# A change to a kernel

A Trainium2 kernel in raw Bass. Each change is traced through the code before it is run; then its result is given, and at the end why.

## The inputs

The reference program's inputs, by name, type and shape:

~~~text
L0_attn_hidden_states: float32 [4, 256, 512]
L0_attn_Wq: float32 [4096, 512]
L0_attn_bq: float32 [4096]
L0_attn_Wk: float32 [1024, 512]
L0_attn_bk: float32 [1024]
L0_attn_Wv: float32 [1024, 512]
L0_attn_bv: float32 [1024]
L0_attn_Wo: float32 [512, 4096]
L0_attn_M: float32 [8, 128, 128]
L0_attn_z: float32 [8, 128]
L0_ffn_W_base: float32 [512, 512]
L0_ffn_b_base: float32 [512]
L0_ffn_W_router: float32 [8, 512]
L0_ffn_A: float32 [8, 16, 512]
L0_ffn_B: float32 [8, 512, 16]
L1_attn_in_proj_w: float32 [18560, 512]
L1_attn_conv_w: float32 [10240, 1, 4]
L1_attn_conv_b: float32 [10240]
L1_attn_dt_bias: float32 [128]
L1_attn_A_log: float32 [128]
L1_attn_D: float32 [128]
L1_attn_norm_w: float32 [8192]
L1_attn_out_proj_w: float32 [512, 8192]
L1_ffn_W_up: float32 [512, 512]
L1_ffn_gate_w: float32 [4, 512]
L1_ffn_expert_bias: float32 [4]
L1_ffn_lora_A: float32 [4, 8, 512]
L1_ffn_lora_B: float32 [4, 512, 8]
~~~

## The kernel

This version passes the check below. Parts that the changes do not touch are left out, as marked.

~~~python
import concourse.bass as bass
import numpy as np
from concourse import mybir
from contextlib import ExitStack
F32 = mybir.dt.float32
F32R = mybir.dt.float32r
ALU = mybir.AluOpType
ACT = mybir.ActivationFunctionType
AX = mybir.AxisListType
P = 128
TOKENS, DIM = 1024, 512
NT = TOKENS // P
KT = DIM // P
HALF = 512
SEQS, CHUNKS = 4, 2
# ... lines 16 to 18 left out
SH, SP_, SG = 128, 64, 8
GH = SH // SG
UH = GH // 2
CT = UH * SP_ // P
INTER = SH * SP_
CONV_TILES = 2 + 2 * CT
PROJ_TILES = 2 + 4 * CT
TAPS = 4
PAR = CONV_TILES * (TAPS + 1) + 2 * 2 * CT
# ... lines 28 to 30 left out
UNIT = 2 * NT * UH + SEQS * UH
STEPS = 2 * NT
# ... lines 33 to 40 left out
def mixer_kernel(nc, x_in, wq, bq, wo, mt, z, ffn0, ffn1, w_in, w_dt, par, dt_bias, a_log, w_out, out):
    sems = []
    with ExitStack() as ctx:
# ... lines 44 to 49 left out
        bank = ctx.enter_context(nc.psum_tensor("bank", [P, 8, HALF], F32))
        ident = sb("ident", [P, P])
# ... lines 52 to 55 left out
        xdt = sb("xdt", [P, 2, UH * SP_])
        ssm_norm = Norm(nc, ctx, sems, "pn", x, ident, bank, xn=xdt)
        with ExitStack() as inner:
            n = Norm(nc, inner, sems, "e0n", x, ident, bank)
            w = ExpertWeights(nc, inner, sems, "e0", *ffn0, experts=8, rank=16)
            attention_sems = []
            attention_block(nc, attention_sems, x, xh, xl, ident, bank, x_in, wq, bq, wo, mt, z, w, n)
            experts_block(nc, sems, "e0", x, xh, xl, ident, bank, w, n, experts=8, rank=16, top2=True,
                          scaling=2.0, next_norm=ssm_norm, finished=attention_sems)
        with ExitStack() as inner:
            ssm_block(nc, inner, sems, ssm_norm, x_saved, ident, bank, x, xh, xl, xdt, w_bufs, w_in, w_dt, par, dt_bias,
                      a_log, w_out, ncs_dram, ecs_dram, units_dram, ffn1, out)
class Norm:
    def __init__(self, nc, ctx, sems, tag, x, ident, bank, xn=None):
        self.x, self.ident, self.bank = x, ident, bank
        def sb(name, shape, dt=F32):
            return ctx.enter_context(nc.sbuf_tensor(f"{tag}_{name}", shape, dt))
        def sem(name):
            return taken(nc, sems, (f"{tag}_{name}"))
# ... lines 75 to 87 left out
def rsqrt_vector(nc, dve, link, small, sd_ready, waits=1):
# ... lines 89 to 96 left out
    def link(ins):
        count[0] += 1
        ins.then_inc(n.chain, 1)
        dve.wait_ge(n.chain, count[0])
# ... lines 101 to 106 left out
        last = nc.vector.bn_aggr(n.mv[:, t, :], n.stats[:, t, :])
# ... lines 108 to 110 left out
    link(nc.vector.scalar_tensor_tensor(out=n.small[:, 4, :], in0=n.mv[:, :, 0], scalar=-1.0,
                                        in1=n.small[:, 5, :], op0=ALU.mult, op1=ALU.mult))
# ... lines 113 to 137 left out
def norm_tensor(nc, pe, n, after=None):
    for t in range(NT):
# ... lines 140 to 142 left out
        for k in range(KT):
            last = nc.tensor.transpose(n.bank[:, t % 2, k * P:(k + 1) * P], n.xn[:, t % 2, k * P:(k + 1) * P],
                                       n.ident[:])
# ... lines 146 to 148 left out
def three_pass(nc, out, ah, al, bh, bl, first, last):
    nc.tensor.matmul(out, ah, bh, start=first, stop=False)
    nc.tensor.matmul(out, ah, bl, start=False, stop=False)
    return nc.tensor.matmul(out, al, bh, start=False, stop=last)
def attention_block(nc, sems, x, xh, xl, ident, bank, x_in, wq, bq, wo, mt, z, next_weights, next_norm):
    with ExitStack() as ctx:
        def sb(name, shape, dt=F32):
            return ctx.enter_context(nc.sbuf_tensor("a_" + name, shape, dt))
        def sem(name):
            return taken(nc, sems, ("a_" + name))
        n = Norm(nc, ctx, sems, "a", x, ident, bank)
# ... lines 160 to 200 left out
        with nc.Block() as block:
            @block.sync
            def _(sp):
# ... lines 204 to 207 left out
                with nc.allow_non_contiguous_dma("first query head's bias of each group"):
# ... lines 209 to 220 left out
            def _(pool):
                nc.gpsimd.memset(ident[:], 1.0).then_inc(zeroed, 1)
                pool.wait_ge(zeroed, 1)
                nc.gpsimd.affine_select(out=ident[:], in_=ident[:], compare_op=ALU.is_equal, fill=0.0, base=0,
# ... lines 225 to 284 left out
            def _(dve):
                count = [0]
                def link(ins):
                    count[0] += 1
                    ins.then_inc(chain, 1)
                    dve.wait_ge(chain, count[0])
# ... lines 291 to 304 left out
                for i in range(1, AH + 2):
# ... lines 306 to 313 left out
                    if i <= AH:
# ... lines 315 to 321 left out
                        first = (h % 2) * NT
                        link(nc.vector.tensor_scalar(rden[:, h % 2, :], bank[:, 5, first:first + NT], DEN_EPS, None,
# ... lines 324 to 402 left out
def experts_block(nc, sems, tag, x, xh, xl, ident, bank, w, n, *, experts, rank, top2, scaling, split_low=False,
# ... lines 404 to 406 left out
    with ExitStack() as ctx:
        def sb(name, shape, dt=F32):
            return ctx.enter_context(nc.sbuf_tensor(f"{tag}_{name}", shape, dt))
        def sem(name):
            return taken(nc, sems, (f"{tag}_{name}"))
# ... lines 412 to 433 left out
        with nc.Block() as block:
# ... lines 435 to 471 left out
                def link(ins):
                    count[0] += 1
                    ins.then_inc(chain, 1)
                    dve.wait_ge(chain, count[0])
# ... lines 476 to 532 left out
            def _(pe):
# ... lines 534 to 557 left out
                for hf in range(2):
                    pe.wait_ge(hw_ready, (hf + 1) * NT // 2)
                    for q in range(NT // 2):
                        last = nc.tensor.transpose(bank[0:ER, hf, q * P:(q + 1) * P], hw[:, hf * NT // 2 + q, :],
                                                   ident[:])
# ... lines 563 to 573 left out
        last = three_pass(nc, bank[:, 2 * (j % 2) + hf, :], w_h[:, j % 2, k, :], w_l[:, j % 2, k, :],
                          xh[:, k, cols], xl[:, k, cols], k == 0, k == KT - 1)
    return last
def ssm_block(nc, ctx, sems, n, x_saved, ident, bank, acc, xh, xl, xdt, w_bufs, w_in, w_dt, par, dt_bias, a_log, w_out,
# ... lines 578 to 580 left out
    def sem(name):
        return taken(nc, sems, ("m_" + name))
    CW = UH * P
    XW = UH * SP_
    CONV_PAR = CONV_TILES * (TAPS + 1)
    par_all = sb("par_all", [P, SG, PAR])
    par_conv = sb("par_conv", [P, CONV_PAR])
    par_dn = sb("par_dn", [P, PAR - CONV_PAR])
# ... lines 589 to 592 left out
    mt = sb("mt", [P, ROW_BUFS, UH, P])
# ... lines 594 to 617 left out
    with ExitStack() as earlier:
        xc = earlier.enter_context(nc.sbuf_tensor("m_xc", [P, 2, CT, TOKENS], F32))
        gate = earlier.enter_context(nc.sbuf_tensor("m_gate", [P, 2, CT, TOKENS], F32))
# ... lines 621 to 625 left out
    positive, abs_exp, recip, square = (xc[:, 1, i, :] for i in range(CT))
    series, dt_cm, adt, ncs = (gate[:, 1, i, :] for i in range(CT))
# ... lines 628 to 636 left out
    wa_h, wb_h, b_h = weight_parts(xh[:].rearrange("p k t -> p (k t)"))
    wa_l, wb_l, b_l = weight_parts(xl[:].rearrange("p k t -> p (k t)"))
    hwt_h = z_h[0:ER, :, :, :].rearrange("p a c l -> p a (c l)")
    hwt_l = z_l[0:ER, :, :, :].rearrange("p a c l -> p a (c l)")
    xn = wo_raw
    spare = w_raw[:].rearrange("p a k c -> p (a k c)")
    used = [0]
    def small_part(size):
        used[0] += size
        return spare[:, used[0] - size:used[0]]
    hl = small_part(NT * (ER + E_N)).rearrange("p (t c) -> p t c", t=NT)
    hw = small_part(NT * ER).rearrange("p (t c) -> p t c", t=NT)
    sel = small_part(3 * NT * E_N).rearrange("p (i t e) -> p i t e", i=3, t=NT)
    best = small_part(2 * NT).rearrange("p (i t) -> p i t", i=2)
    rank_of = small_part(E_N)
    bias_sb = small_part(E_N)
    csmall = small_part(6 * NT).rearrange("p (i t) -> p i t", i=6)
    dt_loaded = sem("dt_loaded")
    bias_loaded = sem("bias_loaded")
    dt_hi = sem("dt_hi")
    dt_split = sem("dt_split")
    dt_mm = sem("dt_mm")
    ones_ready = sem("ones_ready")
    a_ready = sem("a_ready")
    abs_ready = sem("abs_ready")
    e_ready = sem("e_ready")
    positive_ready = sem("positive_ready")
    chain = sem("chain")
    dt_ready = sem("dt_ready")
    ncs_ready = sem("ncs_ready")
# ... lines 667 to 672 stand in the diff
    ecs_stored = sem("ecs_stored")
    units_stored = sem("units_stored")
    acc_zeroed = sem("acc_zeroed")
    sq_zeroed = sem("sq_zeroed")
    par_loaded = sem("par_loaded")
    pool_built = sem("pool_built")
    conv_par_ready = sem("conv_par_ready")
    dn_par_ready = sem("dn_par_ready")
    w_loaded = [sem(f"w_loaded{i}") for i in range(W_BUFS)]
    w_hi = sem("w_hi")
    w_split = sem("w_split")
    wo_loaded = [sem(f"wo_loaded{i}") for i in range(WO_BUFS)]
    wo_hi = sem("wo_hi")
    wo_split = sem("wo_split")
    rows_loaded = [sem(f"rows_loaded{i}") for i in range(ROW_BUFS)]
    e_loaded = [sem(f"e_loaded{i}") for i in range(2)]
    unit_loaded = [sem(f"unit_loaded{i}") for i in range(2)]
    load_begun = sem("load_begun")
    proj_done = sem("proj_done")
    first_tap = sem("first_tap")
    conv_done = sem("conv_done")
    silu_done = sem("silu_done")
    gate_done = sem("gate_done")
    clamped = sem("clamped")
    decay_ready = sem("decay_ready")
    mt_ready = sem("mt_ready")
    cb_first_done = sem("cb_first_done")
    cb_last_done = sem("cb_last_done")
    cb_ready = sem("cb_ready")
    cb_across_done = sem("cb_across_done")
# ... lines 703 to 771 left out
    def own(kind):
        return kind != "lead"
    def ahead(kind, s):
        return kind != "last" if s >= STEPS else kind != "lead"
    def behind(kind, s):
        return kind != "lead" and (s >= 0 or kind != "first")
    def has_tile(kind, m):
        return kind != "last" if m >= LEAD else kind != "lead"
# ... lines 780 to 790 left out
    def spread(values):
        return values.unsqueeze(2).to_broadcast([P, UH, SP_])
# ... lines 793 to 796 left out
    def run(step, prepare):
        for s in range(NT, STEPS):
            prepare(s)
            step(-1, s, "lead")
        for g in range(SG):
            kind = "first" if g == 0 else "last" if g == SG - 1 else "middle"
            for s in range(STEPS):
                step(g, s, kind)
    with nc.Block() as block:
        @block.sync
        def _(sp):
# ... lines 808 to 836 left out
            def load_unit(g, half):
                sp.dma_start(unit[:, half, :], unit_parts[g, half]).then_inc(unit_loaded[half], 16)
# ... lines 839 to 859 left out
            sp.dma_start(par_all[:], par).then_inc(par_loaded, 16)
# ... lines 861 to 866 left out
            def prepare(s):
                if s == 12:
                    sp.wait_ge(ncs_ready, 1)
                    sp.dma_start(ncs_dram.rearrange("t h s -> h t s"),
                                 ncs.rearrange("p (t s) -> p t s", t=NT)).then_inc(ncs_stored, 16)
                if s == 13:
                    sp.wait_ge(ncs_stored, 16)
                    for row in range(ROW_BUFS):
                        load_rows(0, row)
                if s == 14:
                    sp.wait_ge(exps_ready, 1)
                    sp.dma_start(ecs_dram, ecs[:].rearrange("p a b -> p (a b)")).then_inc(ecs_stored, 16)
                    sp.wait_ge(packed_ready, 3)
                    sp.dma_start(units_dram.rearrange("u p c -> p u c"), packed).then_inc(units_stored, 16)
                    sp.wait_ge(ecs_stored, 16)
                    load_e(0, 1)
                    load_e(0, 3)
                    sp.wait_ge(units_stored, 16)
            def step(g, s, kind):
# ... lines 886 to 894 left out
                if own(kind) and ahead(kind, s + ROW_BUFS):
# ... lines 896 to 898 left out
                    if has_tile(kind, m) and has_tile(kind, m + 5):
                        sp.wait_ge(w_split, tile_at(g, m + 2))
                        sp.sem_inc(load_begun, 1)
                        load_tile(g, m + 5)
                if s % 2 == 1 and own(kind) and ahead(kind, s + 4):
                    sp.wait_ge(y_ready, at(g, s))
                    load_e(g, s + 4)
                if own(kind) and t == 3 and (half == 0 or kind != "last"):
                    sp.wait_ge(xdt_ready, at(g, NT * half))
                    load_unit(g + half, 1 - half)
            run(step, prepare)
            for t in range(NT):
                sp.wait_ge(added, t + 1)
                sp.dma_start(out[t], acc[:, t, :]).then_inc(stored, 16)
            sp.wait_ge(stored, 16 * NT)
        @block.gpsimd
        def _(pool):
            nc.gpsimd.memset(ones[:], 1.0)
            nc.gpsimd.memset(causal[:], 1.0).then_inc(pool_built, 1)
            pool.wait_ge(pool_built, 1)
            nc.gpsimd.affine_select(out=causal[:], in_=causal[:], compare_op=ALU.is_ge, fill=0.0, base=0,
                                    pattern=[[1, P]], channel_multiplier=-1).then_inc(pool_built, 1)
            nc.gpsimd.memset(ones_row, 1.0).then_inc(ones_ready, 1)
            nc.gpsimd.memset(sq_acc[:], 0.0).then_inc(sq_zeroed, 1)
            pool.wait_ge(sq_zeroed, 1)
            pool.wait_ge(dt_hi, 1)
            nc.gpsimd.tensor_tensor(dt_l, dt_raw.rearrange("p (k h) -> p k h", k=KT), f(dt_h),
                                    ALU.subtract).then_inc(dt_split, 1)
            def prepare(s):
                if s == NT:
                    w_low(-1, LEAD)
                    w_low(-1, LEAD + 1)
                if s == STEPS - 1:
                    pool.wait_ge(units_stored, 16)
                    nc.gpsimd.memset(acc[:], 0.0).then_inc(acc_zeroed, 1)
            def w_low(g, m):
                pool.wait_ge(w_hi, tile_at(g, m))
                nc.gpsimd.tensor_tensor(w_l[:, m % 2, :, :], w_raw[:, m % W_BUFS, :, :],
                                        f(w_h[:, m % 2, :, :]), ALU.subtract).then_inc(w_split, 1)
            def to_chunk_end(g, s):
                g, s = g + s // STEPS, s % STEPS
                half, t = divmod(s, NT)
                pool.wait_ge(xdt_ready, at(g, s))
                pool.wait_ge(unit_loaded[half], (g + 1) * 16)
                pool.wait_ge(off_done, pair(g, s - 2))
                first = 2 * NT * UH + t // CHUNKS * UH
                nc.gpsimd.tensor_tensor(xdd[:].rearrange("p (h c) -> p h c", h=UH),
                                        xdt[:, s % 2, :].rearrange("p (h c) -> p h c", h=UH),
                                        spread(unit[:, half, first:first + UH]), ALU.mult).then_inc(xdd_ready, 1)
            def step(g, s, kind):
                t = s % NT
                for m in EARLY[s] + LATE[s]:
                    if has_tile(kind, m) and has_tile(kind, m + 2):
                        w_low(g, m + 2)
                if own(kind):
                    pool.wait_ge(zh_ready, at(g, s))
                    nc.gpsimd.tensor_tensor(z_l[:, s % 2, :, :], zg[:], f(z_h[:, s % 2, :, :]),
                                            ALU.subtract).then_inc(zl_ready, 1)
                    pool.wait_ge(sq_ready, at(g, s))
                    nc.gpsimd.tensor_tensor(ysq[:, 0:2, :], ysq[:, 0:2, :], ysq[:, 2:4, :],
                                            ALU.add).then_inc(sq_pair, 1)
                    pool.wait_ge(sq_pair, g * STEPS + (s + 1))
                    nc.gpsimd.tensor_tensor(sq_acc[:, t, :], sq_acc[:, t, :], ysq[:, 0, :],
                                            ALU.add).then_inc(sq_first, 1)
                    pool.wait_ge(sq_first, g * STEPS + (s + 1))
                    nc.gpsimd.tensor_tensor(sq_acc[:, t, :], sq_acc[:, t, :], ysq[:, 1, :],
                                            ALU.add).then_inc(sq_summed, 1)
                if s % 2 == 1 and ahead(kind, s + 1):
# ... lines 967 to 990 left out
            run(step, prepare)
# ... lines 992 to 997 left out
        def _(act):
# ... lines 999 to 1001 left out
            def evict(g, m):
# ... lines 1003 to 1006 left out
                if is_conv[n]:
                    act.wait_ge(conv_par_ready, g + (2 if n >= LEAD else 1))
                    act.wait_ge(z_ready if ORDER[n] < 2 else y_ready, at(g, free))
                    w = conv_par(m)
                    nc.scalar.activation(dst, src, ACT.Identity, bias=par_conv[:, w + TAPS:w + TAPS + 1],
                                         scale=par_conv[:, w + TAPS - 1:w + TAPS]).then_inc(first_tap, 1)
# ... lines 1013 to 1022 left out
            def decay(g, s):
                g, s = g + s // STEPS, s % STEPS
                half, t = divmod(s, NT)
                act.wait_ge(rows_loaded[s % ROW_BUFS], (g * (STEPS // ROW_BUFS) + (s // ROW_BUFS + 1)) * 16)
                act.wait_ge(unit_loaded[half], (g + 1) * 16)
                for h in range(UH):
                    own_row = unit[:, half, NT * UH + t * UH + h:NT * UH + t * UH + h + 1]
                    last = nc.scalar.activation(mt[:, s % ROW_BUFS, h, :], mt[:, s % ROW_BUFS, h, :], ACT.Relu,
                                                bias=own_row)
                last.then_inc(clamped, 1)
                act.wait_ge(clamped, at(g, s))
                slot = mt[:, s % ROW_BUFS, :, :]
                nc.scalar.activation(slot, slot, ACT.Exp, scale=-1.0).then_inc(decay_ready, 1)
# ... lines 1036 to 1042 left out
            def weights_high(t):
                if t == 1:
                    act.wait_ge(dt_loaded, 16)
                    nc.scalar.activation(dt_h, dt_raw.rearrange("p (k h) -> p k h", k=KT), ACT.Copy).then_inc(dt_hi, 1)
                if t in (3, 5):
                    w_high(-1, LEAD + t // 4)
            norm_scalar(nc, act, n, xh, after=weights_high)
            def prepare(s):
                if s == NT:
                    act.wait_ge(bias_loaded, 32)
                    nc.scalar.activation(a_pos[:], alog[:], ACT.Exp).then_inc(a_ready, 1)
                    act.wait_ge(dt_mm, 1)
                    pre = bank[:, 4:6, :].rearrange("p a c -> p (a c)")
                    nc.scalar.activation(abs_exp, pre, ACT.Abs, bias=bias[:, 0:1]).then_inc(abs_ready, 1)
                    act.wait_ge(abs_ready, 1)
                    nc.scalar.activation(abs_exp, abs_exp, ACT.Exp, scale=-1.0).then_inc(e_ready, 1)
                    nc.scalar.activation(positive, pre, ACT.Relu, bias=bias[:, 0:1]).then_inc(positive_ready, 1)
                if s == 13:
                    act.wait_ge(ncs_ready, 1)
                    v = ncs.rearrange("p (b c s) -> p b c s", b=SEQS, c=CHUNKS)
                    nc.scalar.activation(ecs[:], v[:, :, 1, :], ACT.Exp, scale=-1.0)
                    for b in range(SEQS):
                        last = nc.scalar.activation(end[:, b, :], v[:, b, 0, :], ACT.Exp, bias=neg_last[:, b:b + 1])
                    last.then_inc(exps_ready, 1)
            def step(g, s, kind):
                half, t = divmod(s, NT)
                for m in EARLY[s]:
                    if has_tile(kind, m):
                        evict(g, m)
                        if has_tile(kind, m + 2):
                            w_high(g, m + 2)
# ... lines 1074 to 1080 stand in the diff
                if s == STEPS - 1 and kind != "last":
                    act.wait_ge(cb_across_done, g + 2)
# ... lines 1083 to 1088 stand in the diff
                for m in LATE[s]:
                    if has_tile(kind, m):
                        evict(g, m)
                        w_high(g, m + 2)
                if own(kind):
                    act.wait_ge(y_ready, at(g, s))
                    act.wait_ge(sq_summed, at(g, s - 1))
                    nc.scalar.activation(ysq[:], y[:], ACT.Square).then_inc(sq_ready, 1)
                    act.wait_ge(z_ready, at(g, s))
                    act.wait_ge(out_done, at(g, s - 2))
                    nc.scalar.activation(z_h[:, s % 2, :, :], zg[:], ACT.Copy).then_inc(zh_ready, 1)
                for m in LATE[s]:
                    if has_tile(kind, m):
                        silu(g, m)
                if kind == "last" and s == NT + 1:
                    act.wait_ge(ew_loaded, 80)
                    act.wait_ge(ew_padded, 1)
                    act.wait_ge(proj_done, tile_at(LAST, LEAD - 1))
                    nc.scalar.activation(wa_h, wa_raw, ACT.Copy).then_inc(ew_hi, 1)
                if kind == "last" and s in (NT + 2, NT + 3):
                    ks = slice(2 * (s % 2), 2 * (s % 2) + 2)
                    nc.scalar.activation(wb_h[:, ks, :], wb_raw[:, ks, :], ACT.Copy).then_inc(ew_hi, 1)
                if kind == "last" and s == NT + 4:
                    nc.scalar.activation(b_h, b_raw, ACT.Copy).then_inc(ew_hi, 1)
                if kind == "last" and s == STEPS - 2:
                    act.wait_ge(crs_ready, 1)
                    for t in range(HT):
                        nc.scalar.activation(acc[:, t, :], acc[:, t, :], ACT.Identity,
                                             scale=csmall[:, 5, t:t + 1]).then_inc(scaled, 1)
            def root_of_sums(hf):
                act.wait_ge(cvar_ready, hf + 1)
# ... lines 1120 to 1135 left out
                nc.scalar.activation(hwt_h[:, hf, :], bank[0:ER, hf, :], ACT.Copy).then_inc(hwt_hi, 1)
            run(step, prepare)
            root_of_variance(0)
            high(0)
            root_of_sums(1)
            high(1)
            read_a(0)
            high(2)
            read_a(1)
            high(3)
            read_a(2)
            read_a(3)
            root_of_variance(1)
            lora_high(0)
            high(4)
            high(5)
            read_a(4)
            high(6)
            read_a(5)
            high(7)
            read_a(6)
            read_a(7)
            lora_high(1)
        @block.vector
        def _(dve):
            count = [0]
            def link(ins):
                count[0] += 1
                ins.then_inc(chain, 1)
                dve.wait_ge(chain, count[0])
            def term(k):
# ... lines 1167 to 1175 stand in the diff
                    link(nc.vector.reciprocal(recip, recip))
# ... lines 1177 to 1185 stand in the diff
                    nc.vector.scalar_tensor_tensor(out=dt_cm, in0=series, scalar=2.0, in1=positive,
                                                   op0=ALU.mult, op1=ALU.add).then_inc(dt_ready, 1)
# ... lines 1188 to 1193 stand in the diff
                        last = nc.vector.tensor_tensor_scan(ncs[:, cols], ones_row, adt[:, cols], 0.0, ALU.mult, ALU.add)
# ... lines 1195 to 1200 stand in the diff
                    dve.wait_ge(dt_turned, 1)
                    nc.vector.tensor_copy(packed[:, :, 0:heads].rearrange("p u (t h) -> p t u h", t=NT),
                                          bank[:, 4:6, :].rearrange("p a (q u h) -> p (a q) u h", u=UNITS, h=UH)
                                          ).then_inc(packed_ready, 1)
                    dve.wait_ge(rest_turned, 1)
# ... lines 1206 to 1217 stand in the diff
                dst = place(m).rearrange("p (b l) -> p b l", b=SEQS)
                length = TOKENS // SEQS
                for back in range(1, TAPS):
                    w = conv_par(m) + TAPS - 1 - back
                    ins = nc.vector.scalar_tensor_tensor(
                        out=dst[:, :, back:], in0=src[:, :, 0:length - back], scalar=par_conv[:, w:w + 1],
                        in1=dst[:, :, back:], op0=ALU.mult, op1=ALU.add)
                    if back < TAPS - 1:
                        ins.then_inc(tap_chain, 1)
                        dve.wait_ge(tap_chain, (conv_at(g, m) - LEAD_CONVS - 1) * (TAPS - 2) + back)
                ins.then_inc(conv_done, 1)
            def add_out(g, s):
                dve.wait_ge(out_done, at(g, s))
                dve.wait_ge(acc_zeroed, 1)
                nc.vector.tensor_tensor(acc[:, s % NT, :], acc[:, s % NT, :], bank[:, 7, :],
                                        ALU.add).then_inc(acc_added, 1)
            def times_dt(g, s):
                g, s = g + s // STEPS, s % STEPS
                half, t = divmod(s, NT)
                dve.wait_ge(unit_loaded[half], (g + 1) * 16)
                dve.wait_ge(x_turned, at(g, s))
                dve.wait_ge(diag_done, at(g, s - 2))
                if s % 2 == 0:
                    dve.wait_ge(xdd_ready, pair(g, s - 2))
                nc.vector.tensor_tensor(xdt[:, s % 2, :].rearrange("p (h c) -> p h c", h=UH),
                                        bank[:, 6, :].rearrange("p (h c) -> p h c", h=UH),
                                        spread(unit[:, half, t * UH:(t + 1) * UH]), ALU.mult).then_inc(xdt_ready, 1)
            def wo_low(g, half, k):
                dve.wait_ge(wo_hi, wo_at(g, half, k))
                nw = 2 * CT + half * CT + k
                nc.vector.scalar_tensor_tensor(out=wo_l[:, k, :], in0=wo_raw[:, k % WO_BUFS, :],
                                               scalar=par_dn[:, nw:nw + 1], in1=f(wo_h[:, k, :]),
                                               op0=ALU.mult, op1=ALU.subtract).then_inc(wo_split, 1)
            def cb_evict(part):
                nc.vector.tensor_tensor(cb[:, part * CT:(part + 1) * CT, :],
                                        bank[:, 5, :].rearrange("p (b c) -> p b c", c=P),
                                        causal[:].unsqueeze(1).to_broadcast([P, CT, P]),
                                        ALU.mult).then_inc(cb_ready, 1)
            def mask(g, s):
                g, s = g + s // STEPS, s % STEPS
                dve.wait_ge(decay_ready, at(g, s))
                dve.wait_ge(cb_ready, g * 2 + (1 if s < CT else 2))
                slot = mt[:, s % ROW_BUFS, :, :]
                nc.vector.tensor_tensor(slot, slot, cb[:, s % NT, :].unsqueeze(1).to_broadcast([P, UH, P]),
                                        ALU.mult).then_inc(mt_ready, 1)
            def step(g, s, kind):
                half, t = divmod(s, NT)
                if behind(kind, s - 2):
# ... lines 1266 to 1275 stand in the diff
                    dve.wait_ge(dn_par_ready, g + 1)
                if s == STEPS - 1 and kind != "last":
                    dve.wait_ge(cb_last_done, g + 2)
                    cb_evict(1)
                if ahead(kind, s + 1) and s != STEPS - 1:
                    times_dt(g, s + 1)
                if own(kind) and t == 1:
                    for k in range(CT):
                        wo_low(g, half, k)
                for m in EARLY[s]:
                    if has_tile(kind, m) and is_conv[m % TILES]:
                        taps(g, m)
                if s == STEPS - 2 and kind != "last":
                    dve.wait_ge(cb_first_done, g + 2)
                    cb_evict(0)
                if own(kind):
                    if s % 2 == 1:
                        dve.wait_ge(off_done, pair(g, s))
                        dve.wait_ge(e_loaded[s // 2 % 2], (g * 4 + (s // 4 + 1)) * 32)
                        off = e[:, s // 2 % 2, :, :]
                        nc.vector.tensor_tensor(off, bank[:, 5, :].rearrange("p (c l) -> p c l", c=CT), off,
                                                ALU.mult).then_inc(off_ready, 1)
                    dve.wait_ge(diag_done, at(g, s))
                    dve.wait_ge(ecs_stored, 16)
                    dve.wait_ge(sq_ready, at(g, s - 1))
                    dve.wait_ge(z_ready, at(g, s - 1))
                    for ct in range(CT):
                        d = half * CT + ct
                        last = nc.vector.scalar_tensor_tensor(
                            out=y[:, ct, :], in0=xc[:, half, ct, t * P:(t + 1) * P], scalar=par_dn[:, d:d + 1],
                            in1=bank[:, 4, ct * P:(ct + 1) * P], op0=ALU.mult, op1=ALU.add)
                    if s % 2 == 1:
                        last.then_inc(dx_added, 1)
                        dve.wait_ge(dx_added, g * (STEPS // 2) + (s // 2 + 1))
                        dve.wait_ge(off_ready, pair(g, s))
                        last = nc.vector.tensor_tensor(y[:], y[:], off, ALU.add)
                    last.then_inc(y_ready, 1)
                    dve.wait_ge(y_ready, at(g, s))
                    dve.wait_ge(zl_ready, at(g, s - 1))
                    if t == 0:
# ... lines 1316 to 1327 stand in the diff
            def variance_of_sums(hf):
                tiles = slice(hf * HT, (hf + 1) * HT)
                dve.wait_ge(ssum_done, hf + 1)
                dve.wait_ge(w_split, tile_at(LAST, LEAD - 1))
                nc.vector.tensor_scalar(csmall[:, 0, tiles], bank[:, 3, tiles], 1.0 / INTER, SSM_EPS,
                                        ALU.mult, ALU.add).then_inc(cvar_ready, 1)
            def sums_to_scale(hf):
                tiles = slice(hf * HT, (hf + 1) * HT)
                rsqrt_vector(nc, dve, link, csmall[:, :, tiles], csd_ready, hf + 1)
                dve.sem_inc(crs_ready, 1)
            def statistics(t):
                dve.wait_ge(combined, t + 1)
                return n.statistics(nc, t)
            def variance(hf, last):
                link(last)
                for t in range(hf * HT, (hf + 1) * HT):
                    last = nc.vector.bn_aggr(n.mv[:, t, :], n.stats[:, t, :])
                link(last)
                tiles = slice(hf * HT, (hf + 1) * HT)
                nc.vector.tensor_scalar(n.small[:, 0, tiles], n.mv[:, tiles, 1], LN_EPS, None,
                                        ALU.add).then_inc(nvar_ready, 1)
            def variance_to_scale(hf):
                tiles = slice(hf * HT, (hf + 1) * HT)
                rsqrt_vector(nc, dve, link, n.small[:, :, tiles], nsd_ready, hf + 1)
                link(nc.vector.scalar_tensor_tensor(out=n.small[:, 4, tiles], in0=n.mv[:, tiles, 0], scalar=-1.0,
                                                    in1=n.small[:, 5, tiles], op0=ALU.mult, op1=ALU.mult))
            def normalise(t):
                if t >= HT:
                    dve.wait_ge(xn_turned, t - HT + 1)
                nc.vector.tensor_scalar(xn[:, t % HT, :], acc[:, t, :], n.small[:, 5, t:t + 1], n.small[:, 4, t:t + 1],
                                        ALU.mult, ALU.add).then_inc(xn_ready, 1)
# ... lines 1359 to 1396 left out
            run(step, prepare)
# ... lines 1398 to 1432 left out
        def _(pe):
# ... lines 1434 to 1444 left out
            def turn(g, s):
# ... lines 1446 to 1450 left out
                for ct in range(CT):
                    last = nc.tensor.transpose(bank[:, 6, ct * P:(ct + 1) * P], xc[:, half, ct, t * P:(t + 1) * P],
                                               ident[:])
                last.then_inc(x_turned, 1)
            def diag(g, s):
# ... lines 1456 to 1458 left out
                for h in range(UH):
# ... lines 1460 to 1472 left out
            def add_up(g, s):
                pe.wait_ge(zl_ready, at(g, s))
                pe.wait_ge(acc_added, at(g, s - 1))
                half, t = divmod(s, NT)
                if t == 0:
                    pe.wait_ge(wo_split, wo_at(g, half, CT - 1))
                for ct in range(CT):
                    last = three_pass(nc, bank[:, 7, :], z_h[:, s % 2, ct, :], z_l[:, s % 2, ct, :],
                                      wo_h[:, ct, :], wo_l[:, ct, :], ct == 0, ct == CT - 1)
                last.then_inc(out_done, 1)
            def dt_half(hf):
                cols = slice(hf * HALF, (hf + 1) * HALF)
                for k in range(KT):
                    last = three_pass(nc, bank[:, 4 + hf, :], dt_h[:, k, :], dt_l[:, k, :], xh[:, k, cols], xl[:, k, cols],
                                      k == 0, k == KT - 1)
                return last
            def first_half_of_dt(t):
                if t == 5:
                    pe.wait_ge(dt_split, 1)
                    pe.wait_ge(n.lo_ready, NT // 2)
                    dt_half(0)
            norm_tensor(nc, pe, n, first_half_of_dt)
            def prepare(s):
                if s == NT:
                    pe.wait_ge(n.lo_ready, NT)
                    dt_half(1).then_inc(dt_mm, 1)
                if s == 13:
                    pe.wait_ge(dt_ready, 1)
                    pe.wait_ge(positive_ready, 1)
                    for t in range(NT):
# ... lines 1503 to 1517 stand in the diff
                    cols = slice((part * CT + i) * P, (part * CT + i + 1) * P)
                    last = nc.tensor.matmul(bank[:, 5, i * P:(i + 1) * P], b_cm[:, cols], c_cm[:, cols],
                                            start=True, stop=True)
                return last
            def step(g, s, kind):
                if ahead(kind, s + 1) and s != STEPS - 1:
                    turn(g, s + 1)
                if own(kind):
                    diag(g, s)
                if s == STEPS - 2 and kind != "last":
                    pe.wait_ge(silu_done, conv_at(g, C_TILE))
                    pe.wait_ge(off_ready, pair(g, s - 1))
                    within(0).then_inc(cb_first_done, 1)
                if own(kind) and s % 2 == 1 and s != STEPS - 1:
                    across(g, s)
                todo = [m for m in PROJECTED[s] if has_tile(kind, m)]
                if s == STEPS - 1:
                    for m in todo:
                        project(g, m, 0)
                    if kind != "last":
                        pe.wait_ge(cb_ready, g * 2 + 4)
                    if own(kind):
                        across(g, s)
                    for m in todo:
                        project(g, m, 1)
                    if kind != "last":
                        pe.wait_ge(cb_across_ready, g + 2)
                        turn(g, s + 1)
                else:
                    for m in todo[:1]:
# ... lines 1548 to 1557 left out
                if s == STEPS - 2 and kind != "last":
# ... lines 1559 to 1561 left out
                    for b in range(SEQS):
                        first = b * CHUNKS * P
                        last = nc.tensor.matmul(bank[:, 6, b * P:(b + 1) * P], b_cm[:, first:first + P],
                                                c_cm[:, first + P:first + 2 * P], start=True, stop=True)
# ... lines 1566 to 1573 left out
            def turn_norm(t):
# ... lines 1575 to 1579 left out
                for k in range(KT):
                    last = nc.tensor.transpose(bank[:, turn_bank(t), k * P:(k + 1) * P],
                                               xn[:, t % HT, k * P:(k + 1) * P], ident[:])
# ... lines 1583 to 1603 left out
            def turn_lora(hf):
                pe.wait_ge(hw_ready, (hf + 1) * HT)
                pe.wait_ge(xn_lo, HT - 1 if hf == 0 else NT - 1)
                for q in range(HT):
                    last = nc.tensor.transpose(bank[0:ER, hf, q * P:(q + 1) * P], hw[:, hf * HT + q, :], ident[:])
# ... lines 1609 to 1615 left out
            run(step, prepare)
# ... lines 1617 to 1692 left out
~~~

## The check

Each version is built for the chip and then run in the instruction-level simulator with its race detector on. The run must end, and the outputs must be finite and agree with the reference within bounds. A version can fail by a data race, a semaphore race, a deadlock, NaN or inf, wrong values, a read of memory that it has not written, or a refusal by the build. The simulator fills memory that was never written with NaN and refuses most reads of bytes that still belong to an earlier tile.

## Change 1, to the kernel above

~~~diff
--- before.py
+++ after.py
@@ -667,6 +667,7 @@
     exps_ready = sem("exps_ready")
     dt_turned = sem("dt_turned")
     rest_turned = sem("rest_turned")
+    end_turned = sem("end_turned")
     packed_ready = sem("packed_ready")
     x_stored = sem("x_stored")
     ncs_stored = sem("ncs_stored")
@@ -1074,7 +1075,7 @@
                 if own(kind) and t == 1:
                     for k in range(CT):
                         wo_high(g, half, k)
-                if ahead(kind, s + 2):
+                if ahead(kind, s + 2) and not (kind == "lead" and s == STEPS - 1):
                     decay(g, s + 2)
                 if kind == "last" and s == STEPS - 3:
                     root_of_sums(0)
@@ -1083,6 +1084,8 @@
                     act.wait_ge(off_done, pair(g, s))
                     nc.scalar.activation(cb_across[:], bank[:, 6, :].rearrange("p (b s) -> p b s", b=SEQS),
                                          ACT.Copy).then_inc(cb_across_ready, 1)
+                if kind == "lead" and s == STEPS - 1:
+                    decay(g, s + 2)
                 for m in EARLY[s]:
                     if has_tile(kind, m) and is_conv[m % TILES]:
                         silu(g, m)
@@ -1167,9 +1170,14 @@
                 link(nc.vector.scalar_tensor_tensor(out=series, in0=series, scalar=1.0 / (2 * k + 1), in1=square,
                                                     op0=ALU.add, op1=ALU.mult))
             norm_vector(nc, dve, n, xh, xl)
-            def prepare(s):
+            def copy_conv_par(g):
+                nc.vector.tensor_copy(par_conv[:], par_all[:, bass.ds(g, 1), 0:CONV_PAR].rearrange(
+                    "p a b -> p (a b)")).then_inc(conv_par_ready, 1)
+                dve.wait_ge(conv_par_ready, g + 1)
+            def prepare_dt(s):
                 if s == NT:
                     dve.wait_ge(par_loaded, 16)
+                    copy_conv_par(0)
                     dve.wait_ge(pool_built, 2)
                     dve.wait_ge(e_ready, 1)
                     link(nc.vector.tensor_scalar(recip, abs_exp, 2.0, None, ALU.add))
@@ -1177,9 +1185,10 @@
                     link(nc.vector.tensor_tensor(abs_exp, abs_exp, recip, ALU.mult))
                     link(nc.vector.tensor_tensor(square, abs_exp, abs_exp, ALU.mult))
                 if s == 11:
-                    link(nc.vector.tensor_scalar(series, square, 1.0 / 13.0, None, ALU.mult))
-                    for k in range(5, 0, -1):
-                        term(k)
+                    term(4)
+                    term(3)
+                    term(2)
+                    term(1)
                     link(nc.vector.scalar_tensor_tensor(out=series, in0=series, scalar=1.0, in1=abs_exp,
                                                         op0=ALU.add, op1=ALU.mult))
                     dve.wait_ge(positive_ready, 1)
@@ -1188,6 +1197,11 @@
                     dve.wait_ge(dt_ready, 1)
                     dve.wait_ge(a_ready, 1)
                     link(nc.vector.tensor_scalar(adt, dt_cm, a_pos[:, 0:1], None, ALU.mult))
+            def prepare_late(s):
+                if s == 10:
+                    link(nc.vector.tensor_scalar(series, square, 1.0 / 13.0, None, ALU.mult))
+                    term(5)
+                if s == 12:
                     dve.wait_ge(ones_ready, 1)
                     for t in range(NT):
                         cols = slice(t * P, (t + 1) * P)
@@ -1195,6 +1209,7 @@
                     link(last)
                     v = ncs.rearrange("p (b c s) -> p b c s", b=SEQS, c=CHUNKS)
                     nc.vector.tensor_scalar(neg_last[:], v[:, :, 0, P - 1], -1.0, None, ALU.mult).then_inc(ncs_ready, 1)
+            def prepare_turned(s):
                 if s == 13:
                     heads = NT * UH
                     dve.wait_ge(x_stored, 16)
@@ -1206,12 +1221,18 @@
                     nc.vector.tensor_scalar(packed[:, :, heads:2 * heads].rearrange("p u (t h) -> p t u h", t=NT),
                                             bank[:, 6:8, :].rearrange("p a (q u h) -> p (a q) u h", u=UNITS, h=UH),
                                             -1.0, None, ALU.mult).then_inc(packed_ready, 1)
+                if s == 14:
+                    heads = NT * UH
+                    dve.wait_ge(end_turned, 1)
                     nc.vector.tensor_copy(packed[:, :, 2 * heads:].rearrange("p u (b h) -> p b u h", b=SEQS),
                                           bank[:, 4, :].rearrange("p (b u h) -> p b u h", u=UNITS, h=UH)
                                           ).then_inc(packed_ready, 1)
                     dve.wait_ge(packed_ready, 3)
                     nc.vector.tensor_copy(unit[:, 0, :], packed[:, 0, :]).then_inc(unit_loaded[0], 16)
                     dve.wait_ge(unit_loaded[0], 16)
+            def prepare(s):
+                prepare_dt(s)
+                prepare_turned(s)
             def taps(g, m):
                 dve.wait_ge(first_tap, conv_at(g, m))
                 src = both(m).rearrange("p a (b l) -> p (a b) l", b=2)
@@ -1266,10 +1287,8 @@
                     add_out(g, s - 2)
                 if kind == "last" and s == STEPS - 3:
                     variance_of_sums(0)
-                if s == NT and kind != "last":
-                    nc.vector.tensor_copy(par_conv[:], par_all[:, bass.ds(g + 1, 1), 0:CONV_PAR].rearrange(
-                        "p a b -> p (a b)")).then_inc(conv_par_ready, 1)
-                    dve.wait_ge(conv_par_ready, g + 2)
+                if s == NT and kind in ("first", "middle"):
+                    copy_conv_par(g + 1)
                 if s == 0 and own(kind):
                     nc.vector.tensor_copy(par_dn[:], par_all[:, bass.ds(g, 1), CONV_PAR:PAR].rearrange(
                         "p a b -> p (a b)")).then_inc(dn_par_ready, 1)
@@ -1316,12 +1335,16 @@
                         dve.wait_ge(gate_done, gate_at(g, half * LEAD - 1))
                     nc.vector.tensor_tensor(zg[:], y[:], gate[:, half, :, t * P:(t + 1) * P],
                                             ALU.mult).then_inc(z_ready, 1)
+                if kind == "lead" and s == STEPS - 1:
+                    times_dt(g, s + 1)
                 if ahead(kind, s + 2):
                     mask(g, s + 2)
                 if kind == "last" and s == STEPS - 3:
                     sums_to_scale(0)
-                if s == STEPS - 1 and kind != "last":
+                if s == STEPS - 1 and kind in ("first", "middle"):
                     times_dt(g, s + 1)
+                if kind == "lead":
+                    prepare_late(s)
                 for m in LATE[s]:
                     if has_tile(kind, m):
                         taps(g, m)
@@ -1503,15 +1526,18 @@
                         last = nc.tensor.transpose(bank[:, 4 + t // 4, (t % 4) * P:(t % 4 + 1) * P],
                                                    dt_cm[:, t * P:(t + 1) * P], ident[:])
                     last.then_inc(dt_turned, 1)
+                    pe.wait_ge(ncs_ready, 1)
+                    for t in range(NT):
+                        last = nc.tensor.transpose(bank[:, 6 + t // 4, (t % 4) * P:(t % 4 + 1) * P],
+                                                   ncs[:, t * P:(t + 1) * P], ident[:])
+                    last.then_inc(rest_turned, 1)
+                if s == 14:
                     pe.wait_ge(exps_ready, 1)
-                    for t in range(NT):
-                        nc.tensor.transpose(bank[:, 6 + t // 4, (t % 4) * P:(t % 4 + 1) * P], ncs[:, t * P:(t + 1) * P],
-                                            ident[:])
-                    pe.wait_ge(packed_ready, 1)
+                    pe.wait_ge(packed_ready, 2)
                     for b in range(SEQS):
                         last = nc.tensor.transpose(bank[:, 4, b * P:(b + 1) * P], end[:, b, :], ident[:])
-                    last.then_inc(rest_turned, 1)
-                if s == 14:
+                    last.then_inc(end_turned, 1)
+                if s == 15:
                     pe.wait_ge(packed_ready, 3)
             def within(part):
                 for i in range(CT):
~~~

### Trace

1. The hunks in order.
   - Declarations: new semaphore `end_turned`.
   - ACT step, two hunks: for lead and s=15, `decay(g, s + 2)` moves behind the `cb_across` copy (bank 6, `mt`, `clamped`, `decay_ready`).
   - DVE: `copy_conv_par`; `prepare` becomes `prepare_dt`; the group 0 copy of `par_conv` moves to the start of prepare 8.
   - DVE series: the 1/13 seed and `term(5)` move to `prepare_late(10)`; terms 4 to 1 stay at 11.
   - DVE scan and `neg_last` move to `prepare_late(12)` (`ncs`, `ncs_ready`).
   - DVE packing: the third `packed` copy and the `unit` copy move to 14 behind `end_turned`; banks 4 to 7.
   - DVE step: the `par_conv` copy is limited to first and middle; lead s=15 does `times_dt` before `mask`; `prepare_late` precedes the LATE taps.
   - PE: `ncs` transposes wait `ncs_ready`; `end` transposes move to 14; the wait for `packed_ready` 3 moves to 15.

2. `conv_par_ready` counts. Prepare 8 copies g=0 and waits `g + 1` = 1. At g=0, s=8, `copy_conv_par(1)` waits 2; at g=6 `copy_conv_par(7)` waits 8. The removed lead trip copied `g + 1` = 0 and waited 1, so the total is still 8. ACT's `evict` for g=-1, n>=LEAD waits `g + 2` = 1, and `par_loaded` precedes the copy on DVE. This closes: same values, earlier producer.

3. Series. Does splitting the recurrence lose a factor? Order on DVE: square is linked at prepare 8; step 10 writes series = square/13 and runs `term(5)`; prepare 11 runs 4, 3, 2, 1, then the final combine. The old order was seed, 5, 4, 3, 2, 1. Every one of these goes through `link`, and `count[0]` increases by one per wait, so moving the calls leaves `chain` consistent. `taps` uses `tap_chain`, not `chain`.
   Can a tile overwrite the operands in between? `square` is xc half 1 and was already live from 8 to 11. `series` and `adt` are gate half 1, rows 0 and 2, now live from 10 and through step 12. `has_tile("lead", m)` allows only m >= LEAD. The placement table is left out, but rows 1 and 3 of the same half (`dt_cm`, `ncs`) already lived across steps 11 to 13, and `gate_at(g, half * LEAD - 1)` makes half 1 of gate depend on the tiles below LEAD. No printed line has a lead tile write them.

4. Scan at 12. Prepare 11 ends with the linked `adt`; `prepare_late(12)` waits `ones_ready`, scans, links the last scan and signals `ncs_ready`. Consumers are SP prepare 12, ACT prepare 13 and PE prepare 13.
   Does SP's earlier wait block DVE? SP prepare 12 waits `ncs_ready` while DVE must first pass the EARLY[12] taps, which need ACT `evict`, PE projection and weights. SP has finished step 11 by then, and `load_tile(g, m + 5)` runs at tile m's step. A tile evicted in EARLY[12] was loaded at m-5 or before, and `w_high(g, m + 2)` needs a load made at m-3. With 18 tiles for 16 steps those fall in earlier steps. `prepare_late` stands before the LATE[12] taps, and ACT's prepare 13 comes after its step 12, so no cycle shows.

5. Prepare 13 and banks 6 and 7. PE transposes `dt_cm` into banks 4 and 5 after `positive_ready`, then waits `ncs_ready` and writes banks 6 and 7, then `rest_turned`. DVE may be reading banks 4 and 5 at that moment. The Trainium skill's PSUM page makes collision a matter of bank × quadrant, and these banks are disjoint. DVE's second copy waits `rest_turned`, signalled on the last ncs transpose; PE matmuls complete in program order by the TensorE page. `exps_ready` is not needed for `ncs` itself, since `ncs_ready` covers the writes. Closed.

6. Prepare 14. PE waits `exps_ready` 1 (so `end` is written) and `packed_ready` 2, then writes bank 4 and signals `end_turned`. Does bank 4 still have a reader? The first copy reads 4:6 and the second 6:8; both precede count 2. DVE at 14 waits `end_turned`, copies, reaches 3, then copies into `unit` and adds 16 to `unit_loaded[0]`. All `packed_ready` increments come from DVE, in sequence. `heads` is assigned again in the new branch, so no unbound name arises.

7. PE now waits for 3 only at prepare 15, so step 14 runs without it. Which banks does step 14 touch? `within(0)` writes bank 5, and the across matmuls write bank 6. Their old readers were packed copies one and two, covered by the wait for 2. The third copy reads only `bank[:, 4, :]`. Projections use `2 * (j % 2) + hf`, banks 0 to 3. Bank 4's next writer is `diag` at g=0, s=0, after prepare 15. The possible collision closes on the wait for 3 there.
   If `end` shares space with `e`, `load_e` waits `packed_ready` 3; if with `cb`, `cb_evict(0)` waits a PE matmul issued after the end transposes.

8. Waiting circle at 14. ACT's `decay(-1, 16)` waits `unit_loaded[0]` 16 and `rows_loaded[0]` 16. The unit comes from DVE prepare 14, which waits PE prepare 14, which waits ACT prepare 13 and DVE prepare 13. Rows come from SP prepare 13, behind `ncs_stored`. SP prepare 14 waits `exps_ready` and `packed_ready` 3, neither of which needs SP's step 14. PE step 13 must finish before `end_turned`; its projection waits are left out, but prepare 13 already put DVE behind PE's step 12 the same way, with the two-deep bank ring freed by earlier evictions. Closed as far as the lines show.

9. Lead s=15. ACT: EARLY evictions, wait `cb_across_done` 1, copy bank 6, then `decay(-1, 17)`. The first condition excludes this case and the second includes it, so decay runs once; `clamped` reaches 18.
   PE: projections, `cb_ready` >= 2, more projections, `cb_across_ready` 1, `turn` into bank 6. DVE: `cb_evict(1)` gives 2, `times_dt` waits `x_turned` 17, then `mask` waits `decay_ready` 18.
   Does ACT wait on DVE's `mask` before its copy? No: the copy waits `cb_across_done` from PE step 14 and an `off_done` count for a pair before group 0. PE's `turn` needs that copy, not decay. `times_dt` stood before the LATE taps before, and still does. It writes `xdt`, while `mask` writes `mt` and reads `cb`; the swap shares no bytes. The unit read follows `unit_loaded[0]` >= 16. First and middle groups keep mask, then `times_dt`.

10. Pool at s=15 waits `units_stored` before clearing `acc`; SP stores after `packed_ready` 3, as before. Its `to_chunk_end` waits `xdt_ready` 17, now signalled before `mask`. This only relaxes the order. One more semaphore is taken; the total is not formable from the printed lines.

11. Weighing: no fault survives. The riskiest new access is PE's step 14 writing banks 5 and 6 before `packed_ready` 3; it closes on `pe.wait_ge(packed_ready, 2)`. The remaining doubt is SP's earlier stall in prepare 12 and the unseen tile tables. The forecast is a pass.

Verdict before the run: it passes the check (chance of passing: 88 in 100).

### Result

The version failed with a data race.

~~~text
RaceCondition: Single-core race (core 0)
WRITE(x) without proper synchronization with prior op READ(x) which is DVE instruction #297, but this WRITE is only synchronized with DVE instructions through #296.
Prior Instruction I-8286 : DVE TensorCopy out=[dt.float32@m_unit_set:[[320, 128], [1, 160]]] in=[dt.float32@x_set:[[4096, 128], [1, 160]]]  update:S[m_unit_loaded0]+=16
Current Instruction I-2914 :  PL Memset wait:S[m_units_stored]>=16 out=[dt.float32@x_set:[[4096, 128], [1, 4096]]] mode=Const constant=0  update:S[m_acc_zeroed]++1
~~~

## Trying a fix

The prior operation is `nc.vector.tensor_copy(unit[:, 0, :], packed[:, 0, :])`, DVE instruction #297, reading 160 columns of `x_set`; the current one is Pool's `nc.gpsimd.memset(acc[:], 0.0)` over all 4096 columns. So `packed` lies in the memory that `acc` clears. Pool waits only for `units_stored`. SP starts that store after `packed_ready` 3, which the third packing copy signals, #296 by the message's bound. The `unit` copy comes after that increment and SP never waits for it. The change moved the copy from prepare 13 to prepare 14; before, DVE signals from step 13 or later likely carried it to Pool. A repair must order the clear after the copy itself. A wait for `unit_loaded[0]` at 16 on Pool does so without delaying SP's store.

~~~diff
--- before.py
+++ after.py
@@ -932,4 +932,5 @@
                 if s == STEPS - 1:
                     pool.wait_ge(units_stored, 16)
+                    pool.wait_ge(unit_loaded[0], 16)
                     nc.gpsimd.memset(acc[:], 0.0).then_inc(acc_zeroed, 1)
             def w_low(g, m):
~~~

The copy adds 16 to `unit_loaded[0]` on completion, so the clear now follows its read. The next increment of that semaphore comes from `load_unit(1, 0)`, behind `xdt_ready`, whose DVE producer already waited for 16, so the count is safe. No circle arises: between `packed_ready` 3 and the copy DVE needs nothing from Pool. The remaining risk is another race in left-out aliases that the first report hid. Chance of passing: 85 in 100.

The patched version passed the check.

The pass confirms that Pool's clear now has an ordered path behind the `unit` copy. The wait cures the fault; the patched version was not run on a chip. It gives up only the chance to clear `acc` before that copy ends, and the whole change stays. "SP never waits for it" is too wide: `load_unit` later waits for `xdt_ready`, which follows the copy. The earlier chain through step 13 was a guess at left-out lines.

## Why change 1 failed

The message's rule decides the case: an overwrite by another engine needs a synchronised path from each earlier engine read, and of the engines' reads a store's completion covers only those its issuing engine had waited for or drained. Before the change, waits between prepare 13 and Pool's clear, on left-out lines, likely supplied that path. A chip is exposed too: the Trainium skill's overview calls unsynchronised access to the same memory a real hazard. A late copy could read zeros, though the DMA's latency may usually hide it.

The trace in hindsight. Step 10 went wrong in what it left out. Its sentence is true as far as it goes: "Pool at s=15 waits `units_stored` before clearing `acc`; SP stores after `packed_ready` 3, as before." It took the store for the last reader. Step 6 had already placed the `unit` copy after count 3, but the trace did not ask who overwrites `packed`. The printed `dve.wait_ge(x_stored, 16)` before packing, and the `units_stored` guard on clearing `acc`, point to `packed` lying in `x`.

The passing kernel has the same memset and the same wait, so "as before" looked safe. What had changed was the reader's place, one prepare later, behind DVE's step 13. Step 11's "no fault survives" and its forecast fell with this omission.

Step 4's "18 tiles for 16 steps" also misdescribes the lead, which runs eight steps and only tiles with `m >= LEAD`.

To carry over. When a copy out of a shared buffer moves later, list every later overwrite of that buffer and check that some chain of waits orders it after this copy, not only after the DMA store that reads the same bytes.
